# A change to a kernel

A Trainium2 kernel in raw Bass. Each change is traced through the code before it is run; then its result is given, and at the end why.

## The inputs

The reference program's inputs, by name, type and shape:

~~~text
x: float32 [6250, 256]
src: int32 [106250]
dst: int32 [106250]
edge_attr_64: float32 [106250, 64]
L0_gnn_W: float32 [256, 512]
L0_gnn_b: float32 [256]
L1_gnn_W: float32 [256, 256]
L1_gnn_W_e: float32 [64, 256]
L1_gnn_att_src: float32 [8, 32]
L1_gnn_att_dst: float32 [8, 32]
L1_gnn_att_edge: float32 [8, 32]
L1_gnn_bias: float32 [256]
L1_gnn_gamma: float32 [256]
L1_gnn_beta: float32 [256]
~~~

## The kernel

This version passes the check below. Parts that the changes do not touch are left out, as marked.

~~~python
import concourse.bass as bass
from concourse import mybir
from contextlib import ExitStack
P = 128
N, D, E, EDIM = 6250, 256, 106250, 64
HEADS = 8
C = D // HEADS
GROUP = 16
GROUPS = -(-E // (P * GROUP))
TILES = GROUP * GROUPS
BLOCKS = -(-N // P)
CHUNKS = 7
ROWS = CHUNKS * P
ACC = BLOCKS * P + P
XROW = D + HEADS
WIDE = XROW + HEADS
FULL, LEFT = E // P, E % P
BIG = 1.0e30
LN_EPS = 1.0e-5
fp32 = mybir.dt.float32
i32 = mybir.dt.int32
ALU = mybir.AluOpType
ACT = mybir.ActivationFunctionType
AX = mybir.AxisListType
ENGINE = mybir.EngineType
def wait(engine, semaphore, value):
    if isinstance(value, int) and value <= 0:
        return
    engine.wait_ge(semaphore, value)
class Order:
    def __init__(self, engine, semaphore, start):
        self.engine, self.semaphore, self.start, self.steps = engine, semaphore, start, 0
    def did(self, instruction):
        instruction.then_inc(self.semaphore, 1)
        self.steps += 1
    def settle(self):
        wait(self.engine, self.semaphore, self.start + self.steps)
def cols(start, size):
    return bass.ds(start, size) if not isinstance(start, int) else slice(start, start + size)
def tile_bases(nc, base_row, engine, first_tile):
    _, values = nc.values_load_multi_w_load_instructions(
        base_row[0:1, cols(first_tile, GROUP)], engines=(engine,), min_val=0, max_val=N,
        skip_runtime_bounds_check_because="they are node numbers, at most N for the padding")
    return values
def gnn_kernel(nc, x, src, dst, edge_attr, w0, b0, w1, w_e, att_src, att_dst, att_edge, bias, gamma, beta, out):
    ctx = ExitStack()
    with ctx:
        def sb(name, shape, dt=fp32):
            return ctx.enter_context(nc.sbuf_tensor(name, shape, dt))
        def sem(name):
            return ctx.enter_context(nc.semaphore(name))
        z_dram = nc.dram_tensor("z_dram", (BLOCKS * P, D), fp32).ap()
        x1_dram = nc.dram_tensor("x1_dram", (BLOCKS * P, D), fp32).ap()
        xp_dram = nc.dram_tensor("xp_dram", (BLOCKS * P, XROW), fp32).ap()
        adst_dram = nc.dram_tensor("adst_dram", (ACC, HEADS), fp32).ap()
        cut_dram = nc.dram_tensor("cut_dram", (ROWS * P,), fp32)
        PS = [ctx.enter_context(nc.psum_tensor(f"bank{i}", [P, 512], fp32)) for i in range(8)]
        acc = sb("acc", [P, 3, ACC])
        srcT = sb("srcT", [P, ROWS], i32)
        relT = sb("relT", [P, ROWS])
        base_row = sb("base_row", [1, ROWS], i32)
        a_edge = sb("a_edge", [P, TILES * HEADS])
        ident = sb("ident", [P, P])
        iota = sb("iota", [P, P])
        head_of = sb("head_of", [P, HEADS])
        tile_of = sb("tile_of", [P, GROUP])
        head_row = sb("head_row", [HEADS, P])
        spread = sb("spread", [P, 3, P])
        region = sb("region", [P, 4 * GROUP * XROW])
        taken = [0]
        def carve(*shape):
            size = 1
            for n in shape:
                size *= n
            v = region[:, taken[0]:taken[0] + size]
            taken[0] += size
            if len(shape) == 2:
                v = v.rearrange("p (a b) -> p a b", a=shape[0])
            if len(shape) == 3:
                v = v.rearrange("p (a b c) -> p a b c", a=shape[0], b=shape[1])
            return v
# ... lines 82 to 85 left out
        v_edge = carve(2 * HEADS)
        ones = carve(P)
        rdeg = carve(BLOCKS)
        contB = carve(ROWS)
        shared = taken[0]
        dcur = carve(CHUNKS, P)
        dprev = carve(CHUNKS, P)
        srcf = carve(CHUNKS, P)
        diff = carve(CHUNKS, P)
        cut = carve(CHUNKS, P)
        rel = carve(CHUNKS, P)
        cont = carve(CHUNKS)
        w0_in = carve(2, 2 * D)
        w1_in = carve(2, D)
        we_in = carve(D)
        att_b = carve(3, D)
        prod = carve(3, D)
        d_i = sb("d_i", [P, 3, CHUNKS * P], i32) if False else None
        ints = region[:, taken[0]:taken[0] + 3 * ROWS].bitcast(i32).rearrange("p (a c e) -> p a c e", a=3, c=CHUNKS)
        taken[0] += 3 * ROWS
        assert taken[0] <= 4 * GROUP * XROW, taken[0]
        with ExitStack() as phase:
            blank = phase.enter_context(nc.semaphore("index_blank"))
            loaded = phase.enter_context(nc.semaphore("index_loaded"))
            weights = phase.enter_context(nc.semaphore("weights_loaded"))
            made = phase.enter_context(nc.semaphore("constants_made"))
            cast = phase.enter_context(nc.semaphore("vector_steps"))
            turned = phase.enter_context(nc.semaphore("indices_turned"))
            wturned = phase.enter_context(nc.semaphore("weights_turned"))
            stored = phase.enter_context(nc.semaphore("cuts_stored"))
            maskt = phase.enter_context(nc.semaphore("masks_turned"))
            block = phase.enter_context(nc.Block())
            SRC, CUR, PREV = range(3)
            CASTS, WEIGHTS_READY = 6, 0
            @block.gpsimd
            def _(pool):
                nc.gpsimd.memset(ints[:, SRC, :, :], 0)
                nc.gpsimd.memset(ints[:, CUR, :, :], N)
                nc.gpsimd.memset(ints[:, PREV, :, :], N).then_inc(blank, 1)
                pool.wait_ge(blank, 1)
                nc.gpsimd.memset(ints[0:1, PREV, 0, 0:1], -1).then_inc(blank, 1)
                nc.gpsimd.memset(ones, 1.0)
                nc.gpsimd.memset(v_edge, 0.0)
                nc.gpsimd.iota(iota[:, :], [[1, P]], base=0, channel_multiplier=0,
                               allow_small_or_imprecise_dtypes=True)
                nc.gpsimd.memset(ident[:, :], 0.0).then_inc(made, 1)
                pool.wait_ge(made, 1)
                nc.gpsimd.affine_select(out=ident[:, :], in_=ident[:, :], compare_op=ALU.not_equal, fill=1.0,
                                        base=0, pattern=[[-1, P]], channel_multiplier=1).then_inc(made, 1)
                nc.gpsimd.memset(acc[:, :, :], 0.0).then_inc(made, 1)
            @block.sync
            def _(sp):
                sp.wait_ge(blank, 2)
                whole = 6 * P * P
                rest = FULL - 6 * P
                def rows(first, n):
                    return n * P
                for which, array in ((SRC, src), (CUR, dst)):
                    sp.dma_start(ints[:, which, 0:6, :], array[0:whole].rearrange("(c t e) -> t c e", c=6, e=P)).then_inc(loaded, 16)
                    sp.dma_start(ints[0:rest, which, 6, :], array[whole:FULL * P].rearrange("(t e) -> t e", e=P)).then_inc(loaded, 16)
                    sp.dma_start(ints[rest:rest + 1, which, 6, 0:LEFT], array[FULL * P:E].rearrange("(t e) -> t e", t=1)).then_inc(loaded, 16)
                sp.dma_start(ints[0:1, PREV, 0, 1:P], dst[0:P - 1].rearrange("(t e) -> t e", t=1)).then_inc(loaded, 16)
                sp.dma_start(ints[1:P, PREV, 0, :], dst[P - 1:P - 1 + (P - 1) * P].rearrange("(t e) -> t e", e=P)).then_inc(loaded, 16)
                sp.dma_start(ints[:, PREV, 1:6, :], dst[P * P - 1:whole - 1].rearrange("(c t e) -> t c e", c=5, e=P)).then_inc(loaded, 16)
                sp.dma_start(ints[0:rest, PREV, 6, :], dst[whole - 1:FULL * P - 1].rearrange("(t e) -> t e", e=P)).then_inc(loaded, 16)
                sp.dma_start(ints[rest:rest + 1, PREV, 6, 0:LEFT + 1], dst[FULL * P - 1:E].rearrange("(t e) -> t e", t=1)).then_inc(loaded, 16)
                sp.wait_ge(cast, CASTS)
                sp.dma_start(cut_dram.ap().rearrange("(c t e) -> t c e", c=CHUNKS, e=P), cut).then_inc(stored, 16)
                sp.wait_ge(stored, 16)
            @block.scalar
            def _(act):
                act.dma_start(w0_in, w0.rearrange("(k p) i -> p k i", p=P)).then_inc(weights, 16)
                act.dma_start(w1_in, w1.rearrange("(k p) o -> p k o", p=P)).then_inc(weights, 16)
                act.dma_start(we_in[0:EDIM, :], w_e[:, :]).then_inc(weights, 16)
                act.dma_start(we_in[EDIM:2 * EDIM, :], w_e[:, :]).then_inc(weights, 16)
                for n, att in enumerate((att_src, att_dst, att_edge)):
                    act.dma_start(att_b[:, n, :], att.rearrange("h c -> (h c)").partition_broadcast(P)).then_inc(weights, 16)
                act.dma_start(b0_all, b0.partition_broadcast(P)).then_inc(weights, 16)
                act.wait_ge(turned, 1)
                for n in range(2):
                    width = 4 * P if n == 0 else 3 * P
                    nc.scalar.copy(relT[:, 4 * P * n:4 * P * n + width], PS[n][:, 0:width])
                    nc.scalar.copy(srcT[:, 4 * P * n:4 * P * n + width], PS[2 + n][:, 0:width])
                    nc.scalar.copy(contB[:, 4 * P * n:4 * P * n + width], PS[4 + n][:, 0:width])
                    nc.scalar.copy(base_row[0:1, 4 * P * n:4 * P * n + width], PS[6 + n][0:1, 0:width])
                act.drain().then_inc(maskt, 1)
                act.wait_ge(wturned, 1)
                nc.scalar.copy(w_self[:, :, :].rearrange("p a b -> p (a b)"), PS[0][:, :])
                nc.scalar.copy(w_agg[:, :, :].rearrange("p a b -> p (a b)"), PS[1][:, :])
                nc.scalar.copy(head_row[:, :], PS[2][0:HEADS, 0:P])
            @block.vector
            def _(dve):
                order = Order(dve, cast, 0)
                dve.wait_ge(loaded, 16 * 11)
                order.did(nc.vector.tensor_copy(srcf, ints[:, SRC, :, :]))
                order.did(nc.vector.tensor_copy(dcur, ints[:, CUR, :, :]))
                order.did(nc.vector.tensor_copy(dprev, ints[:, PREV, :, :]))
                order.settle()
                order.did(nc.vector.tensor_tensor(rel, dcur, dcur[:, :, 0:1].to_broadcast([P, CHUNKS, P]), ALU.subtract))
                order.did(nc.vector.tensor_tensor(diff, dcur, dprev, ALU.subtract))
                order.settle()
                order.did(nc.vector.tensor_scalar(cut, diff, -BIG, None, ALU.mult))
                assert order.steps == CASTS
                order.did(nc.vector.tensor_scalar(cont, diff[:, :, 0], -1.0, 1.0, ALU.mult, ALU.add))
                dve.wait_ge(made, 2)
                th = ident[:, :].rearrange("p (t h) -> p t h", h=HEADS)
                order.did(nc.vector.tensor_reduce(head_of[:, :], th.rearrange("p t h -> p h t"), AX.X, ALU.add))
                order.did(nc.vector.tensor_reduce(tile_of[:, :], th, AX.X, ALU.add))
                order.settle()
                for k in range(2):
                    order.did(nc.vector.tensor_copy(spread[:, k, :].rearrange("p (h c) -> p h c", c=C),
                                                    head_of[:, 4 * k:4 * k + 4].unsqueeze(2).to_broadcast([P, 4, C])))
                order.did(nc.vector.tensor_copy(spread[:, 2, 0:HEADS], head_of[:, :]))
                order.did(nc.vector.memset(spread[:, 2, HEADS:P], 0.0))
                dve.wait_ge(weights, 16 * 8)
                for n in range(2):
                    order.did(nc.vector.tensor_copy(w_wide[:, :, 0:D], w1_in) if n == 0 else
                              nc.vector.tensor_tensor(prod[:, 2, :], we_in, att_b[:, 2, :], ALU.mult))
                for n in range(2):
                    for k in range(2):
                        order.settle()
                        order.did(nc.vector.tensor_tensor(prod[:, k, :], w1_in[:, k, :], att_b[:, n, :], ALU.mult))
                        order.settle()
                        order.did(nc.vector.tensor_reduce(w_wide[:, k, D + HEADS * n:D + HEADS * (n + 1)],
                                                          prod[:, k, :].rearrange("p (h c) -> p h c", c=C), AX.X, ALU.add))
                for n in range(2):
                    half = slice(EDIM * n, EDIM * (n + 1))
                    order.did(nc.vector.tensor_reduce(v_edge[half, HEADS * n:HEADS * (n + 1)],
                                                      prod[half, 2, :].rearrange("p (h c) -> p h c", c=C), AX.X, ALU.add))
                order.settle()
            @block.tensor
            def _(pe):
                pe.wait_ge(made, 2)
                pe.wait_ge(cast, CASTS + 1)
                for c in range(CHUNKS):
                    at = slice(P * (c % 4), P * (c % 4) + P)
                    nc.tensor.transpose(PS[c // 4][:, at], rel[:, c, :], ident[:, :])
                    nc.tensor.transpose(PS[2 + c // 4][:, at], srcf[:, c, :], ident[:, :])
                    nc.tensor.matmul(PS[4 + c // 4][:, at], cont[:, c:c + 1].to_broadcast([P, P]), ident[:, :], start=True, stop=True)
                    last = nc.tensor.transpose(PS[6 + c // 4][0:1, at], dcur[:, c, 0:1], ident[:, :])
                last.then_inc(turned, 1)
                pe.wait_ge(maskt, 1)
                pe.wait_ge(weights, 16 * 8)
                pe.wait_ge(cast, CASTS + 3)
                for i in range(4):
                    for o in range(2):
                        nc.tensor.transpose(PS[i // 2][:, D * (i % 2) + P * o:D * (i % 2) + P * (o + 1)],
                                            w0_in[:, o, P * i:P * (i + 1)], ident[:, :])
                nc.tensor.transpose(PS[2][0:HEADS, 0:P], head_of[:, :], ident[:, :]).then_inc(wturned, 1)
        taken[0] = shared
        HALF = GROUP // 2
        ring = carve(2, GROUP, D)
        onehot = sb("onehot", [P, 2 * GROUP, P])
        edge_in = carve(2, GROUP * EDIM)
        edgeT = carve(2, 512)
        x_in = carve(2, D)
        xT = carve(2, D)
        z_out = carve(2, D)
        idx = sb("idx", [P, 4, GROUP], i32)
        assert taken[0] <= 4 * GROUP * XROW, taken[0]
        AGG = PS[0:4]
        TE, AE, ZB = PS[4:6], PS[6], PS[7]
        last_rows = N - (BLOCKS - 1) * P
        with ExitStack() as phase:
            def psem(name):
                return phase.enter_context(nc.semaphore(name))
# ... lines 252 to 269 left out
            def pairs(engine, body):
                for u in range(2):
                    body(u, u, 0)
                with engine.Fori(1, 24) as i:
                    for u in range(2):
                        body(2 * i + u, u, i)
                for s in range(48, GROUPS):
                    body(s, s % 2, s // 2)
            def has_block(s):
                return not isinstance(s, int) or s < BLOCKS
            @block.gpsimd
            def _(pool):
                def group(s, u, i):
                    wait(pool, idx_ready, s + 1)
                    for h in range(2):
                        wait(pool, agg_ready, GROUP * (s - 2) + HALF * (h + 1))
                        pool.sem_inc(gate, 1)
                        for t in range(HALF * h, HALF * (h + 1)):
                            nc.gpsimd.indirect_dma_start(
                                out=ring[:, u, t, :], out_offset=None, in_=x[:, :],
                                in_offset=bass.IndirectOffsetOnAxis(ap=idx[:, u, t:t + 1], axis=0),
                            ).then_inc(gathered[u][h], 16)
                pairs(pool, group)
# ... lines 293 to 384 left out
            def _(act):
                def group(s, u, i):
                    bases = tile_bases(nc, base_row, ENGINE.Activation, GROUP * s)
                    for t in range(GROUP):
                        if t == 1 and has_block(s):
                            act.wait_ge(xt_ready, s + 1)
                            wait(act, z_ready, s - 1)
                            nc.scalar.copy(xT[:, u, :], ZB[:, 0:D]).then_inc(xt_copied, 1)
                        act.wait_ge(agg_ready, GROUP * s + t + 1)
                        wait(act, acc_copied, GROUP * s + t)
                        act.sem_inc(gate, 1)
                        nc.scalar.copy(acc[:, :, bass.ds(bases[t] + 1, P - 1)],
                                       AGG[t % 4][:, 0:3 * P].rearrange("p (a b) -> p a b", a=3)[:, :, 1:P]).then_inc(acc_copied, 1)
                pairs(act, group)
            @block.vector
            def _(dve):
                def build_onehot(unit_tiles, rel_cols, h):
                    nc.vector.tensor_tensor(onehot[:, HALF * h:HALF * (h + 1), :],
                                            iota[:, :].unsqueeze(1).to_broadcast([P, HALF, P]),
                                            rel_cols.unsqueeze(2).to_broadcast([P, HALF, P]), ALU.is_equal).then_inc(onehot_ready, 1)
                def group(s, u, i):
                    bases = tile_bases(nc, base_row, ENGINE.DVE, GROUP * s)
                    for t in range(GROUP):
# ... lines 408 to 412 left out
                        if t == 2 and (not isinstance(s, int) or s + 2 < GROUPS):
                            dve.wait_ge(gathered[u][1], 16 * HALF * (i + 1))
                            nc.vector.tensor_copy(idx[:, u, :], srcT[:, cols(GROUP * s + 2 * GROUP, GROUP)]).then_inc(idx_ready, 1)
                        if t == 1 or t == 5:
                            bank = t // 4
# ... lines 418 to 422 left out
                        if t == 11 and has_block(s):
                            dve.wait_ge(z_ready, s + 1)
                            wait(dve, z_stored[u], 16 * i)
                            nc.vector.tensor_tensor(z_out[:, u, :], ZB[:, D:2 * D], x_in[:, u, :], ALU.add).then_inc(zsum, 1)
                            dve.wait_ge(zsum, s + 1)
                            nc.vector.tensor_tensor(z_out[:, u, :], z_out[:, u, :], b0_all, ALU.add).then_inc(z_summed, 1)
                        if t == 14:
                            dve.wait_ge(ae_ready, s + 1)
                            nc.vector.tensor_copy(a_edge[:, cols(P * s, P)], AE[:, 0:P]).then_inc(ae_copied, 1)
                        dve.wait_ge(acc_copied, GROUP * s + t + 1)
                        wait(dve, agg_free, GROUP * s + t)
                        col = acc[:, :, bass.ds(bases[t], 1)].rearrange("p a o -> p (a o)")
                        nc.vector.scalar_tensor_tensor(
                            out=col, in0=col, scalar=contB[:, cols(GROUP * s + t, 1)],
                            in1=AGG[t % 4][:, 0:3 * P].rearrange("p (a b) -> p a b", a=3)[:, :, 0],
                            op0=ALU.mult, op1=ALU.add).then_inc(agg_free, 1)
                nc.vector.memset(x_in[:, :, :], 0.0).then_inc(xblank, 1)
                for s in range(2):
                    nc.vector.tensor_copy(idx[:, s, :], srcT[:, GROUP * s:GROUP * (s + 1)]).then_inc(idx_ready, 1)
                build_onehot(None, relT[:, 0:HALF], 0)
                pairs(dve, group)
        taken[0] = shared
        z_in, staged, y_mid, x1_new, x1T = carve(2, D), carve(2, D), carve(2, D), carve(2, D), carve(2, D)
        x_wide = carve(2, WIDE)
        stats, moments, spreads = carve(2, 6), carve(2, 2), carve(2, 4)
        DEG = PS[6]
        def skewed(engine, body, depth):
            for j in range(4):
                body(j, j % 2, lambda lag, j=j: (j - lag) // 2)
            with engine.Fori(2, 24) as i:
                for u in range(2):
                    body(2 * i + u, u, lambda lag, u=u: i + (u - lag) // 2)
            for j in range(48, BLOCKS + depth):
                body(j, j % 2, lambda lag, j=j: (j - lag) // 2)
        def inside(b):
            return not isinstance(b, int) or 0 <= b < BLOCKS
        with ExitStack() as phase:
            def psem(name):
                return phase.enter_context(nc.semaphore(name))
# ... lines 462 to 473 left out
            def _(sp):
                def step(j, u, half):
                    if inside(j):
                        wait(sp, y_made, j - 1)
                        sp.dma_start(z_in[:, u, :], z_dram[cols(j * P, P), :]).then_inc(z_loaded[u], 16)
                    if inside(j - 1):
                        sp.wait_ge(x1_ready, j)
                        sp.dma_start(x1_dram[cols((j - 1) * P, P), :], x1_new[:, 1 - u, :]).then_inc(x1_stored[1 - u], 16)
                    if inside(j - 2):
                        sp.wait_ge(wide_copied, j - 1)
                        sp.dma_start(xp_dram[cols((j - 2) * P, P), :], x_wide[:, u, 0:XROW]).then_inc(wide_stored[u], 16)
                        sp.dma_start(adst_dram[cols((j - 2) * P, P), :], x_wide[:, u, XROW:WIDE]).then_inc(wide_stored[u], 16)
                skewed(sp, step, 2)
                for p in range(2):
                    sp.wait_ge(x1_stored[p], 16 * (25 - p))
                    sp.wait_ge(wide_stored[p], 32 * (25 - p))
            @block.tensor
            def _(pe):
                for b in range(BLOCKS):
                    last = nc.tensor.matmul(DEG[:, b:b + 1], acc[0:1, 2, P * b:P * (b + 1)], ones[0:1, 0:1], start=True, stop=True)
                last.then_inc(deg_ready, 1)
                def step(j, u, half):
                    if inside(j):
                        pe.wait_ge(staged_ready, j + 1)
                        wait(pe, y_made, j - 1)
                        for k in range(2):
                            last = nc.tensor.matmul(PS[u][:, 0:D], staged[:, u, P * k:P * (k + 1)], w_agg[:, k, :],
                                                    start=(k == 0), stop=(k == 1))
                        last.then_inc(self_ready, 1)
                    if inside(j - 1):
                        pe.wait_ge(x1_ready, j)
                        wait(pe, x1t_copied, j - 2)
                        for k in range(2):
                            last = nc.tensor.transpose(PS[3 - u][:, P * k:P * (k + 1)], x1_new[:, 1 - u, P * k:P * (k + 1)], ident[:, :])
                        last.then_inc(x1t_ready, 1)
                    if inside(j - 2):
                        pe.wait_ge(x1t_copied, j - 1)
                        wait(pe, wide_copied, j - 3)
                        for k in range(2):
                            last = nc.tensor.matmul(PS[4 + u][:, 0:WIDE], x1T[:, u, P * k:P * (k + 1)], w_wide[:, k, :],
                                                    start=(k == 0), stop=(k == 1))
                        last.then_inc(wide_ready, 1)
                skewed(pe, step, 2)
            @block.scalar
            def _(act):
                def step(j, u, half):
                    if inside(j):
                        wait(act, self_ready, j - 1)
                        act.sem_inc(gate, 1)
                        nc.scalar.copy(staged[:, u, :].rearrange("p (k n) -> p k n", k=2),
                                       acc[:, 0:2, cols(j * P, P)]).then_inc(staged_ready, 1)
                    if inside(j - 1):
                        act.wait_ge(x1t_ready, j)
                        wait(act, wide_ready, j - 2)
                        nc.scalar.copy(x1T[:, 1 - u, :], PS[3 - u][:, 0:D]).then_inc(x1t_copied, 1)
                    if inside(j):
                        act.wait_ge(var_ready, j + 1)
                        nc.scalar.activation(spreads[:, u, 1:2], spreads[:, u, 0:1], ACT.Sqrt).then_inc(sd_ready, 1)
                skewed(act, step, 2)
            @block.vector
            def _(dve):
                dve.wait_ge(deg_ready, 1)
                nc.vector.tensor_scalar(rdeg, DEG[:, 0:BLOCKS], 1.0, None, ALU.max).then_inc(rdeg_steps, 1)
                dve.wait_ge(rdeg_steps, 1)
                nc.vector.reciprocal(rdeg, rdeg).then_inc(rdeg_steps, 1)
                dve.wait_ge(rdeg_steps, 2)
                def step(j, u, half):
                    if inside(j - 1):
                        v = 1 - u
                        dve.wait_ge(sd_ready, j)
                        nc.vector.reciprocal(spreads[:, v, 2:3], spreads[:, v, 1:2]).then_inc(rsd_made, 1)
                        dve.wait_ge(rsd_made, j)
                        wait(dve, x1_stored[v], 16 * half(1))
                        nc.vector.tensor_scalar(x1_new[:, v, :], y_mid[:, v, :], moments[:, v, 0:1], spreads[:, v, 2:3],
                                                ALU.subtract, ALU.mult).then_inc(x1_ready, 1)
                    if inside(j):
                        dve.wait_ge(self_ready, j + 1)
                        dve.wait_ge(z_loaded[u], 16 * (half(0) + 1))
                        nc.vector.scalar_tensor_tensor(out=y_mid[:, u, :], in0=PS[u][:, 0:D], scalar=rdeg[:, cols(j, 1)],
                                                       in1=z_in[:, u, :], op0=ALU.mult, op1=ALU.add).then_inc(y_made, 1)
                        dve.wait_ge(y_made, j + 1)
                        nc.vector.bn_stats(stats[:, u, :], y_mid[:, u, :]).then_inc(stats_made, 1)
                        dve.wait_ge(stats_made, j + 1)
                        dve.sem_inc(gate, 1)
                        nc.vector.bn_aggr(moments[:, u, :], stats[:, u, :]).then_inc(moments_made, 1)
                        dve.wait_ge(moments_made, j + 1)
                        nc.vector.tensor_scalar(spreads[:, u, 0:1], moments[:, u, 1:2], LN_EPS, None, ALU.add).then_inc(var_ready, 1)
                    if inside(j - 2):
                        dve.wait_ge(wide_ready, j - 1)
                        wait(dve, wide_stored[u], 32 * half(2))
                        nc.vector.tensor_copy(x_wide[:, u, :], PS[4 + u][:, 0:WIDE]).then_inc(wide_copied, 1)
                skewed(dve, step, 2)
        SLOTS = 4
# ... lines 567 to 583 left out
        AGG, TR, LOOK, VT, MS = PS[0:4], PS[4], PS[5], PS[6], PS[7]
        NSTEP = 13
        with ExitStack() as phase:
            def psem(name):
                return phase.enter_context(nc.semaphore(name))
# ... lines 589 to 592 left out
            hot_ready = psem("hot_ready")
# ... lines 594 to 613 left out
            def more(s, ahead=1):
                return not isinstance(s, int) or s + ahead < GROUPS
# ... lines 616 to 618 left out
            def _(pool):
                def group(s, u, i):
                    pool.wait_ge(idx_ready, s + 1)
                    wait(pool, agg_ready, GROUP * (s - 3))
                    pool.sem_inc(gate, 1)
                    for t in range(GROUP):
                        nc.gpsimd.indirect_dma_start(
                            out=rows[:, u, t, :], out_offset=None, in_=xp_dram[:, :],
                            in_offset=bass.IndirectOffsetOnAxis(ap=idx[:, u, t:t + 1], axis=0),
                        ).then_inc(gathered[u], 16)
                fours(pool, group)
            @block.sync
            def _(sp):
                def fetch(q, p):
                    bases = tile_bases(nc, base_row, ENGINE.SP, GROUP * q)
                    wait(sp, below_ready, q - 1)
                    for t in range(GROUP):
                        sp.dma_start(windows[:, p, t, :], adst_dram[bass.ds(bases[t], P), :]).then_inc(fetched[p], 16)
                    sp.dma_start(cuts[:, p, :], bass.AP(tensor=cut_dram, offset=q * (GROUP * P),
                                                        ap=[[P, GROUP], [0, HEADS], [1, P + 1]])).then_inc(fetched[p], 16)
                def group(s, u, i):
                    if more(s):
                        fetch(s + 1, (u + 1) % 2)
                fetch(0, 0)
                fours(sp, group)
            FETCHES = 16 * (GROUP + 1)
# ... lines 645 to 706 left out
            def _(act):
                def front(q, k):
                    if k in (2, 4, 6, 8):
                        g = k // 2 - 1
                        act.wait_ge(tr_ready, 4 * q + g + 1)
                        wait(act, looked_up, 4 * q + g - 1)
                        nc.scalar.copy(hotT[:, g % 2, :], TR[:, :]).then_inc(tr_copied, 1)
                    if k == 14:
                        act.wait_ge(below_ready, q + 1)
                        nc.scalar.activation(powers[:, :], below[:, :], ACT.Exp).then_inc(powers_ready, 1)
                def group(s, u, i):
                    bases = tile_bases(nc, base_row, ENGINE.Activation, GROUP * s)
                    for t in range(GROUP):
                        if more(s):
                            front(s + 1, t)
                        act.wait_ge(agg_ready, GROUP * s + t + 1)
                        wait(act, acc_copied, GROUP * s + t)
                        act.sem_inc(gate, 1)
                        nc.scalar.copy(acc[:, :, bass.ds(bases[t] + 1, P - 1)],
                                       AGG[t % 4][:, 0:3 * P].rearrange("p (a b) -> p a b", a=3)[:, :, 1:P]).then_inc(acc_copied, 1)
                for k in range(GROUP):
                    front(0, k)
                fours(act, group)
            @block.vector
            def _(dve):
# ... lines 732 to 789 left out
                def weigh(s, u, p, g):
                    v = rows[:, u, 4 * g:4 * (g + 1), 0:D].rearrange("p t (h c) -> p t h c", c=C)
                    w = weight[:, p, 4 * HEADS * g:4 * HEADS * (g + 1)].rearrange("p (t h) -> p t h", h=HEADS)
                    nc.vector.tensor_tensor(v, v, w.unsqueeze(3).to_broadcast([P, 4, HEADS, C]), ALU.mult).then_inc(weighted, 1)
                def group(s, u, i):
                    p = u % 2
# ... lines 796 to 800 left out
                    if more(s, 4):
                        nc.vector.tensor_copy(idx[:, u, :], srcT[:, cols(GROUP * s + 4 * GROUP, GROUP)]).then_inc(idx_ready, 1)
                    weigh(s, u, p, 1)
                    for t in range(GROUP):
# ... lines 805 to 812 left out
                        wait(dve, agg_free, GROUP * s + t)
                        nc.vector.tensor_tensor(col, col, fac, ALU.mult).then_inc(scaled, 1)
                        dve.wait_ge(acc_copied, GROUP * s + t + 1)
                        dve.wait_ge(scaled, GROUP * s + t + 1)
                        nc.vector.tensor_tensor(col, col, now, ALU.add).then_inc(agg_free, 1)
                    if more(s):
                        assert order.steps == NSTEP, order.steps
                nc.vector.memset(running[:, 0:1], -BIG).then_inc(steps, 1)
                dve.wait_ge(steps, 1)
                for r in range(4):
                    nc.vector.tensor_copy(idx[:, r, :], srcT[:, GROUP * r:GROUP * (r + 1)]).then_inc(idx_ready, 1)
                order = Order(dve, steps, 1)
                for k in range(GROUP):
                    front(0, 0, 0, k, order, FETCHES, 16 * GROUP)
                assert order.steps == NSTEP
                fours(dve, group)
        taken[0] = 0
        x1_in, staged3 = carve(2, D), carve(2, 3 * P)
        x1_bias, x1_beta, y1, t1, g1, y2, result = (carve(2, D) for _ in range(7))
        bias_all, gamma_all, beta_all = carve(D), carve(D), carve(D)
        stats, moments, spreads = carve(2, 6), carve(2, 2), carve(2, 4)
        stats2, moments2, spreads2 = carve(2, 6), carve(2, 2), carve(2, 4)
        rden = carve(2, HEADS)
        with ExitStack() as phase:
            def psem(name):
                return phase.enter_context(nc.semaphore(name))
            vectors = psem("vectors_loaded")
            x1_loaded = [psem(f"x1_loaded{p}") for p in range(2)]
            staged_ready, sums_turned = psem("sums_staged"), psem("sums_turned")
            x1_added = psem("x1_added")
# ... lines 843 to 852 left out
            def _(sp):
                for v, a in ((bias_all, bias), (gamma_all, gamma), (beta_all, beta)):
                    sp.dma_start(v, a.partition_broadcast(P)).then_inc(vectors, 16)
                def step(j, u, half):
                    if inside(j):
                        wait(sp, x1_added, j - 1)
                        sp.dma_start(x1_in[:, u, :], x1_dram[cols(j * P, P), :]).then_inc(x1_loaded[u], 16)
                    if inside(j - 3):
                        sp.wait_ge(result_made, j - 2)
                        n = last_rows if isinstance(j, int) and j - 3 == BLOCKS - 1 else P
                        sp.dma_start(out[cols((j - 3) * P, n), :], result[0:n, 1 - u, :]).then_inc(stored[1 - u], 16)
                skewed(sp, step, 3)
                for p in range(2):
                    sp.wait_ge(stored[p], 16 * (25 - p))
            @block.gpsimd
            def _(pool):
                pool.wait_ge(vectors, 48)
                def step(j, u, half):
                    if inside(j):
                        pool.wait_ge(x1_loaded[u], 16 * (half(0) + 1))
                        wait(pool, y2_made, j - 1)
                        nc.gpsimd.tensor_tensor(x1_bias[:, u, :], x1_in[:, u, :], bias_all, ALU.add)
                        nc.gpsimd.tensor_tensor(x1_beta[:, u, :], x1_in[:, u, :], beta_all, ALU.add).then_inc(x1_added, 1)
                    if inside(j - 1):
                        pool.wait_ge(t1_made, j)
                        wait(pool, y2_made, j - 2)
                        nc.gpsimd.tensor_tensor(g1[:, 1 - u, :], t1[:, 1 - u, :], gamma_all, ALU.mult).then_inc(g1_made, 1)
                skewed(pool, step, 3)
            @block.tensor
            def _(pe):
                def step(j, u, half):
                    if inside(j):
                        pe.wait_ge(staged_ready, j + 1)
                        wait(pe, y1_made, j - 1)
                        for k in range(3):
                            last = nc.tensor.transpose(PS[u][:, P * k:P * (k + 1)], staged3[:, u, P * k:P * (k + 1)], ident[:, :])
                        last.then_inc(sums_turned, 1)
                skewed(pe, step, 3)
            @block.scalar
            def _(act):
                def step(j, u, half):
                    if inside(j):
                        wait(act, sums_turned, j - 1)
                        act.sem_inc(gate, 1)
                        nc.scalar.copy(staged3[:, u, :].rearrange("p (k n) -> p k n", k=3),
                                       acc[:, :, cols(j * P, P)]).then_inc(staged_ready, 1)
                    if inside(j):
                        act.wait_ge(var1_ready, j + 1)
                        nc.scalar.activation(spreads[:, u, 1:2], spreads[:, u, 0:1], ACT.Sqrt).then_inc(sd1_ready, 1)
                    if inside(j - 2):
                        act.wait_ge(var2_ready, j - 1)
                        nc.scalar.activation(spreads2[:, u, 1:2], spreads2[:, u, 0:1], ACT.Sqrt).then_inc(sd2_ready, 1)
                skewed(act, step, 3)
# ... lines 906 to 953 left out
_INS = ['x', 'src', 'dst', 'edge_attr_64', 'L0_gnn_W', 'L0_gnn_b', 'L1_gnn_W', 'L1_gnn_W_e', 'L1_gnn_att_src', 'L1_gnn_att_dst',
        'L1_gnn_att_edge', 'L1_gnn_bias', 'L1_gnn_gamma', 'L1_gnn_beta']
def kernel(**inputs):
# ... lines 957 to 962 left out
    for name in _INS:
        a = _np.ascontiguousarray(inputs[name])
        arrays[f"in_{name}"] = a
        args.append(nc.dram_tensor(f"in_{name}", a.shape, _mybir.dt.from_np(a.dtype), kind="ExternalInput").ap())
    args.append(nc.dram_tensor("out_0", (N, D), _mybir.dt.float32, kind="ExternalOutput").ap())
# ... lines 968 to 971 left out
~~~

## The check

Each version is built for the chip and then run in the instruction-level simulator with its race detector on. The run must end, and the outputs must be finite and agree with the reference within bounds. A version can fail by a data race, a semaphore race, a deadlock, NaN or inf, wrong values, a read of memory that it has not written, or a refusal by the build. The simulator fills memory that was never written with NaN and refuses most reads of bytes that still belong to an earlier tile. The race detector takes semaphore waits and drains, with what follows from them, as order. Queue order serves between TensorE's matmuls and transposes, except in the row-tile case below; on another engine it does not order a compute instruction's write after an earlier compute instruction's read, whatever the distance. It also counts as data races, when nothing orders them, two engines on one PSUM bank and 32-partition quadrant, reads included; two matmuls from different row tiles of one tiling mode into one bank and quadrant; and two Pool instructions in which different Q7 cores both read or both write the same 16 partitions, the cores being counted from each operand's start partition. A wait on an engine's compute instruction covers its earlier compute instructions. Most reads of SBUF or PSUM bytes last written under another tensor's name are refused, padding included.

## Change 1, to the kernel above

~~~diff
--- before.py
+++ after.py
@@ -53,12 +53,14 @@
         x1_dram = nc.dram_tensor("x1_dram", (BLOCKS * P, D), fp32).ap()
         xp_dram = nc.dram_tensor("xp_dram", (BLOCKS * P, XROW), fp32).ap()
         adst_dram = nc.dram_tensor("adst_dram", (ACC, HEADS), fp32).ap()
+        max_dram = nc.dram_tensor("max_dram", (ACC, HEADS), fp32).ap()
         cut_dram = nc.dram_tensor("cut_dram", (ROWS * P,), fp32)
         PS = [ctx.enter_context(nc.psum_tensor(f"bank{i}", [P, 512], fp32)) for i in range(8)]
         acc = sb("acc", [P, 3, ACC])
         srcT = sb("srcT", [P, ROWS], i32)
         relT = sb("relT", [P, ROWS])
         base_row = sb("base_row", [1, ROWS], i32)
+        flag = sb("flag", [1, 1], i32)
         a_edge = sb("a_edge", [P, TILES * HEADS])
         ident = sb("ident", [P, P])
         iota = sb("iota", [P, P])
@@ -95,6 +97,8 @@
         cut = carve(CHUNKS, P)
         rel = carve(CHUNKS, P)
         cont = carve(CHUNKS)
+        jumps = carve(CHUNKS, P)
+        jumped, jumps_all = carve(1), carve(1)
         w0_in = carve(2, 2 * D)
         w1_in = carve(2, D)
         we_in = carve(D)
@@ -113,6 +117,7 @@
             turned = phase.enter_context(nc.semaphore("indices_turned"))
             wturned = phase.enter_context(nc.semaphore("weights_turned"))
             stored = phase.enter_context(nc.semaphore("cuts_stored"))
+            flagged = phase.enter_context(nc.semaphore("jumps_summed"))
             maskt = phase.enter_context(nc.semaphore("masks_turned"))
             block = phase.enter_context(nc.Block())
             SRC, CUR, PREV = range(3)
@@ -187,6 +192,9 @@
                 order.did(nc.vector.tensor_scalar(cut, diff, -BIG, None, ALU.mult))
                 assert order.steps == CASTS
                 order.did(nc.vector.tensor_scalar(cont, diff[:, :, 0], -1.0, 1.0, ALU.mult, ALU.add))
+                order.did(nc.vector.scalar_tensor_tensor(out=jumps, in0=diff, scalar=-1.0, in1=diff, op0=ALU.add, op1=ALU.mult))
+                order.settle()
+                order.did(nc.vector.tensor_reduce(jumped, jumps.rearrange("p c e -> p (c e)"), AX.X, ALU.add))
                 dve.wait_ge(made, 2)
                 th = ident[:, :].rearrange("p (t h) -> p t h", h=HEADS)
                 order.did(nc.vector.tensor_reduce(head_of[:, :], th.rearrange("p t h -> p h t"), AX.X, ALU.add))
@@ -212,6 +220,11 @@
                     half = slice(EDIM * n, EDIM * (n + 1))
                     order.did(nc.vector.tensor_reduce(v_edge[half, HEADS * n:HEADS * (n + 1)],
                                                       prod[half, 2, :].rearrange("p (h c) -> p h c", c=C), AX.X, ALU.add))
+                dve.wait_ge(flagged, 1)
+                order.did(nc.vector.tensor_scalar(jumps_all[0:1, :], PS[7][0:1, 0:1], 1.0, None,
+                                                  ALU.min))
+                order.settle()
+                order.did(nc.vector.tensor_copy(flag[:, :], jumps_all[0:1, :]))
                 order.settle()
             @block.tensor
             def _(pe):
@@ -225,8 +238,10 @@
                     last = nc.tensor.transpose(PS[6 + c // 4][0:1, at], dcur[:, c, 0:1], ident[:, :])
                 last.then_inc(turned, 1)
                 pe.wait_ge(maskt, 1)
+                pe.wait_ge(cast, CASTS + 3)
+                nc.tensor.matmul(PS[7][0:1, 0:1], jumped, ones[:, 0:1], start=True, stop=True).then_inc(flagged, 1)
                 pe.wait_ge(weights, 16 * 8)
-                pe.wait_ge(cast, CASTS + 3)
+                pe.wait_ge(cast, CASTS + 4)
                 for i in range(4):
                     for o in range(2):
                         nc.tensor.transpose(PS[i // 2][:, D * (i % 2) + P * o:D * (i % 2) + P * (o + 1)],
@@ -441,6 +456,104 @@
                     nc.vector.tensor_copy(idx[:, s, :], srcT[:, GROUP * s:GROUP * (s + 1)]).then_inc(idx_ready, 1)
                 build_onehot(None, relT[:, 0:HALF], 0)
                 pairs(dve, group)
+        SPAN = 400
+        SPANS = ACC // SPAN
+        assert SPANS * SPAN == ACC
+        BASES = 4 * P
+        class General:
+            def __init__(self, phase, name, carve):
+                def psem(what):
+                    return phase.enter_context(nc.semaphore(f"{name}_{what}"))
+                self.nodes, self.hot, self.row = carve(ACC), carve(ACC), carve(XROW)
+                spare = onehot[:, :, :].rearrange("p t n -> p (t n)")
+                self.bases_f, self.dst_of, self.unit = spare[0:1, 0:ROWS], spare[:, ROWS:2 * ROWS], spare[:, 2 * ROWS:2 * ROWS + P]
+                self.spare = spare[:, 2 * ROWS + P:]
+                self.iota_ready, self.bases_ready, self.bases_spread = psem("nodes_ready"), psem("bases_ready"), psem("bases_spread")
+                self.prepared = psem("prepared")
+                self.indexed, self.loaded = psem("tile_indexed"), psem("tile_loaded")
+                self.hot_ready, self.summed, self.added = psem("hot_ready"), psem("tile_summed"), psem("sums_added")
+                self.steps = psem("vector_steps")
+                self.gates = {what: psem(f"{what}_gate") for what in ("pool", "vector")}
+            def number_nodes(self):
+                nc.gpsimd.iota(self.nodes, [[1, ACC]], base=0, channel_multiplier=0,
+                               allow_small_or_imprecise_dtypes=True).then_inc(self.iota_ready, 1)
+            def spread_bases(self, pe):
+                pe.wait_ge(self.bases_ready, 1)
+                for n in range(0, ROWS, BASES):
+                    width = min(BASES, ROWS - n)
+                    last = nc.tensor.matmul(PS[n // BASES][:, 0:width], self.unit[0:1, 0:P], self.bases_f[:, n:n + width],
+                                            start=True, stop=True)
+                last.then_inc(self.bases_spread, 1)
+            def prepare(self, dve):
+                nc.vector.memset(acc[:, :, :], 0.0)
+                nc.vector.memset(self.unit, 1.0)
+                nc.vector.tensor_copy(self.bases_f, base_row[0:1, :]).then_inc(self.bases_ready, 1)
+                dve.wait_ge(self.bases_spread, 1)
+                for n in range(0, ROWS, BASES):
+                    width = min(BASES, ROWS - n)
+                    nc.vector.tensor_tensor(self.dst_of[:, n:n + width], relT[:, n:n + width], PS[n // BASES][:, 0:width],
+                                            ALU.add).then_inc(self.prepared, 1)
+                dve.wait_ge(self.prepared, 2)
+                dve.sem_inc(self.added, 2)
+                dve.wait_ge(self.iota_ready, 1)
+            def index_tile(self, dve, t):
+                dve.sem_inc(self.gates["vector"], 1)
+                nc.vector.tensor_copy(idx[:, 0, 0:1], srcT[:, cols(t, 1)])
+                nc.vector.tensor_copy(idx[:, 0, 1:2], self.dst_of[:, cols(t, 1)]).then_inc(self.indexed, 1)
+            def gather(self, pool, target, table, which, semaphore):
+                pool.sem_inc(self.gates["pool"], 1)
+                nc.gpsimd.indirect_dma_start(
+                    out=target, out_offset=None, in_=table,
+                    in_offset=bass.IndirectOffsetOnAxis(ap=idx[:, 0, which:which + 1], axis=0)).then_inc(semaphore, 16)
+            def mark_nodes(self, dve, t):
+                nc.vector.tensor_scalar(self.hot, self.nodes, self.dst_of[:, cols(t, 1)], None, ALU.is_equal).then_inc(self.hot_ready, 1)
+            def sum_tile(self, pe, t, counts):
+                pe.wait_ge(self.hot_ready, t + 1)
+                for c in range(SPANS):
+                    pe.wait_ge(self.added, SPANS * t + c + 1)
+                    hot = self.hot[:, SPAN * c:SPAN * (c + 1)]
+                    banks = PS[3 * (c % 2):3 * (c % 2) + 3]
+                    for k in range(2):
+                        nc.tensor.matmul(banks[k][:, 0:SPAN], self.row[:, P * k:P * (k + 1)], hot, start=True, stop=True)
+                    nc.tensor.matmul(banks[2][0:HEADS, 0:SPAN], counts, hot, start=True, stop=True).then_inc(self.summed, 1)
+            def add_tile(self, dve, t):
+                dve.wait_ge(self.added, SPANS * t + 2)
+                for c in range(SPANS):
+                    dve.wait_ge(self.summed, SPANS * t + c + 1)
+                    at = slice(SPAN * c, SPAN * (c + 1))
+                    banks = PS[3 * (c % 2):3 * (c % 2) + 3]
+                    for k in range(2):
+                        nc.vector.tensor_tensor(acc[:, k, at], acc[:, k, at], banks[k][:, 0:SPAN], ALU.add)
+                    nc.vector.tensor_tensor(acc[0:HEADS, 2, at], acc[0:HEADS, 2, at], banks[2][0:HEADS, 0:SPAN],
+                                            ALU.add).then_inc(self.added, 1)
+        def is_general(engine):
+            return engine.value_load(flag[0:1, 0:1], min_val=0, max_val=1)
+        taken[0] = shared
+        with ExitStack() as phase:
+            g = General(phase, "general0", carve)
+            block = phase.enter_context(nc.Block())
+            @block.gpsimd
+            def _(pool):
+                with pool.If(is_general(pool) != 0):
+                    g.number_nodes()
+                    with pool.Fori(0, TILES) as t:
+                        pool.wait_ge(g.indexed, t + 1)
+                        g.gather(pool, g.row[:, 0:D], x[:, :], 0, g.loaded)
+            @block.tensor
+            def _(pe):
+                with pe.If(is_general(pe) != 0):
+                    g.spread_bases(pe)
+                    with pe.Fori(0, TILES) as t:
+                        pe.wait_ge(g.loaded, 16 * t + 16)
+                        g.sum_tile(pe, t, g.unit[:, 0:HEADS])
+            @block.vector
+            def _(dve):
+                with dve.If(is_general(dve) != 0):
+                    g.prepare(dve)
+                    with dve.Fori(0, TILES) as t:
+                        g.index_tile(dve, t)
+                        g.mark_nodes(dve, t)
+                        g.add_tile(dve, t)
         taken[0] = shared
         z_in, staged, y_mid, x1_new, x1T = carve(2, D), carve(2, D), carve(2, D), carve(2, D), carve(2, D)
         x_wide = carve(2, WIDE)
@@ -827,6 +940,111 @@
                 assert order.steps == NSTEP
                 fours(dve, group)
         taken[0] = 0
+        with ExitStack() as phase:
+            g = General(phase, "general1", carve)
+            at_dst, mixed, best, m_new, m_old = (carve(HEADS) for _ in range(5))
+            found = carve(HEADS + 1)
+            diagonal = carve(HEADS + 1, P)
+            masked = carve(HEADS, P)
+            unlike = carve(P)
+            lowest = carve(ACC // P * HEADS)
+            exps = carve(HEADS)
+            def psem(name):
+                return phase.enter_context(nc.semaphore(name))
+            logits_made, rows_spread = psem("general1_logits_made"), psem("general1_rows_spread")
+            table_blank, table_stored = psem("general1_lowest_made"), psem("general1_table_stored")
+            maxima_loaded, maxima_made, maxima_stored = psem("general1_maxima_loaded"), psem("general1_maxima_made"), psem("general1_maxima_stored")
+            below_made, exps_made, weighed = psem("general1_below_made"), psem("general1_exps_made"), psem("general1_weighed")
+            steps = g.steps
+            block = phase.enter_context(nc.Block())
+            @block.gpsimd
+            def _(pool):
+                with pool.If(is_general(pool) != 0):
+                    g.number_nodes()
+                    pool.wait_ge(table_blank, 1)
+                    pool.dma_start(max_dram[:, :].rearrange("(p k) h -> p (k h)", p=P), lowest).then_inc(table_stored, 16)
+                    pool.wait_ge(table_stored, 16)
+                    with pool.Fori(0, TILES) as t:
+                        pool.wait_ge(g.indexed, t + 1)
+                        g.gather(pool, g.row, xp_dram[:, :], 0, g.loaded)
+                        g.gather(pool, at_dst, adst_dram[:, :], 1, g.loaded)
+                        g.gather(pool, m_old, max_dram[:, :], 1, maxima_loaded)
+                        pool.wait_ge(maxima_made, t + 1)
+                        pool.sem_inc(g.gates["pool"], 1)
+                        nc.gpsimd.indirect_dma_start(
+                            out=max_dram[:, :], out_offset=bass.IndirectOffsetOnAxis(ap=idx[:, 0, 1:2], axis=0),
+                            in_=m_new, in_offset=None).then_inc(maxima_stored, 16)
+                        pool.wait_ge(maxima_stored, 16 * t + 16)
+                    with pool.Fori(0, TILES) as t:
+                        pool.wait_ge(g.indexed, t + (TILES + 1))
+                        g.gather(pool, g.row, xp_dram[:, :], 0, g.loaded)
+                        g.gather(pool, m_old, max_dram[:, :], 1, maxima_loaded)
+            @block.tensor
+            def _(pe):
+                with pe.If(is_general(pe) != 0):
+                    g.spread_bases(pe)
+                    with pe.Fori(0, TILES) as t:
+                        pe.wait_ge(logits_made, t + 1)
+                        for n in range(2):
+                            nc.tensor.matmul(PS[n][:, :], g.unit, diagonal[:, 4 * n:4 * n + 4, :].rearrange("p h e -> p (h e)"),
+                                             start=True, stop=True)
+                        nc.tensor.matmul(PS[2][:, 0:P], g.unit, diagonal[:, HEADS, :], start=True, stop=True).then_inc(rows_spread, 1)
+                    with pe.Fori(0, TILES) as t:
+                        pe.wait_ge(weighed, t + 1)
+                        g.sum_tile(pe, t, exps)
+            @block.scalar
+            def _(act):
+                with act.If(is_general(act) != 0):
+                    with act.Fori(0, TILES) as t:
+                        act.wait_ge(below_made, t + 1)
+                        nc.scalar.activation(exps, mixed, ACT.Exp).then_inc(exps_made, 1)
+            @block.vector
+            def _(dve):
+                with dve.If(is_general(dve) != 0):
+                    nc.vector.memset(lowest, -BIG).then_inc(table_blank, 1)
+                    g.prepare(dve)
+                    with dve.Fori(0, TILES) as t:
+                        order = Order(dve, steps, 7 * t)
+                        g.index_tile(dve, t)
+                        dve.wait_ge(g.loaded, 32 * t + 32)
+                        mine = a_edge[:, cols(HEADS * t, HEADS)]
+                        order.did(nc.vector.tensor_tensor(mixed, at_dst, mine, ALU.add))
+                        order.settle()
+                        order.did(nc.vector.tensor_tensor(mixed, mixed, g.row[:, D:XROW], ALU.add))
+                        order.settle()
+                        order.did(nc.vector.scalar_tensor_tensor(out=found[:, 0:HEADS], in0=mixed, scalar=0.2, in1=mixed,
+                                                                 op0=ALU.mult, op1=ALU.max))
+                        order.did(nc.vector.tensor_copy(found[:, HEADS:HEADS + 1], g.dst_of[:, cols(t, 1)]))
+                        order.settle()
+                        dve.sem_inc(g.gates["vector"], 1)
+                        nc.vector.tensor_copy(mine, found[:, 0:HEADS])
+                        nc.vector.tensor_tensor(diagonal, ident[:, :].unsqueeze(1).to_broadcast([P, HEADS + 1, P]),
+                                                found.unsqueeze(2).to_broadcast([P, HEADS + 1, P]), ALU.mult).then_inc(logits_made, 1)
+                        dve.wait_ge(rows_spread, t + 1)
+                        order.did(nc.vector.tensor_scalar(unlike, PS[2][:, 0:P], found[:, HEADS:HEADS + 1], -BIG, ALU.not_equal, ALU.mult))
+                        order.settle()
+                        for n in range(2):
+                            last = nc.vector.tensor_tensor(masked[:, 4 * n:4 * n + 4, :], PS[n][:, :].rearrange("p (h e) -> p h e", h=4),
+                                                           unlike.unsqueeze(1).to_broadcast([P, 4, P]), ALU.add)
+                        order.did(last)
+                        order.settle()
+                        order.did(nc.vector.tensor_reduce(best, masked, AX.X, ALU.max))
+                        order.settle()
+                        dve.wait_ge(maxima_loaded, 16 * t + 16)
+                        nc.vector.tensor_tensor(m_new, best, m_old, ALU.max).then_inc(maxima_made, 1)
+                        dve.wait_ge(maxima_stored, 16 * t + 16)
+                        assert order.steps == 7
+                    with dve.Fori(0, TILES) as t:
+                        g.index_tile(dve, t)
+                        dve.wait_ge(maxima_loaded, 16 * t + 16 * (TILES + 1))
+                        nc.vector.tensor_tensor(mixed, a_edge[:, cols(HEADS * t, HEADS)], m_old, ALU.subtract).then_inc(below_made, 1)
+                        g.mark_nodes(dve, t)
+                        dve.wait_ge(exps_made, t + 1)
+                        dve.wait_ge(g.loaded, 16 * t + (32 * TILES + 16))
+                        heads = g.row[:, 0:D].rearrange("p (h c) -> p h c", c=C)
+                        nc.vector.tensor_tensor(heads, heads, exps.unsqueeze(2).to_broadcast([P, HEADS, C]), ALU.mult).then_inc(weighed, 1)
+                        g.add_tile(dve, t)
+        taken[0] = 0
         x1_in, staged3 = carve(2, D), carve(2, 3 * P)
         x1_bias, x1_beta, y1, t1, g1, y2, result = (carve(2, D) for _ in range(7))
         bias_all, gamma_all, beta_all = carve(D), carve(D), carve(D)
~~~

### Trace

1. Hunks in order.
- `max_dram` (DRAM, ACC×HEADS) and `flag` (SBUF [1,1] int32) are added.
- `jumps`, `jumped`, `jumps_all` are carved from `region` (896+2 columns).
- Semaphore `flagged` is added.
- On Vector, a `scalar_tensor_tensor` and a `tensor_reduce` go in after `cont`, both counted on `cast`. The tail reads `PS[7]` and writes `jumps_all`, then `flag`.
- On Tensor, a 1×1 matmul into `PS[7]` follows `maskt`, and the later wait moves to `CASTS + 4`.
- `General` and a guarded block come after phase 2 (`acc`, `onehot`, `idx`, PS[0:6]).
- A second guarded block comes before the last phase (region from 0, `max_dram`, `a_edge`, PS[0:6]).

2. Does the carve still fit? The hidden lines carve `w_self`, `w_agg`, `w_wide` and `b0_all`. From their uses these are 512+512+544+256=1824 columns, if nothing else is there. Adding 16+128+49+896 gives `shared`≈2913. Six arrays of 896 bring 8289, `cont` 8296, the new parts 9194, weights and products (1024+512+256+768+768) 12522, and `ints` 15210. The limit is 4·16·264=16896, so the assert holds.

3. Do the `General` objects fit in `region`? ACC=49·128+128=6400. The first takes 6400+6400+264=13064 above 2913, which is 15977. The second takes 13064 plus 40+9+1152+1024+128+400+8=15825. Both are under 16896. Their `onehot` view holds 32·128=4096 columns and uses 2·896+128=1920. SPANS=6400/400=16, so that assert is exact.

4. SBUF total: printed tensors are `acc` 76800, `region` 67584, three index arrays 10752, `a_edge` 832·32=26624, the small constants 3168, `onehot` 16384 and `idx` 256 bytes: 201568 per partition. The Trainium skill gives about 208 KiB (212992) usable. The allocations of lines 567 to 583 are left out, so the total cannot be closed. The growth is one 4-byte `flag`, at most a small pad.

5. Do the `cast` counts still match? Steps 1 to 6 are unchanged, so `sp.wait_ge(cast, CASTS)` still means `cut`. Step 7 is `cont`, 8 `jumps`, 9 `jumped`, 10 `head_of`, 11 `tile_of`. The matmul waits for 9, which is `jumped`. The transposes wait for 10, and the only product they need is `head_of`. Formerly 9 was `tile_of`, one later than necessary, so the new value is enough. `assert order.steps == CASTS` precedes the additions.

6. Are the two new Vector steps ordered on their inputs? `diff` was step 5, and `order.settle()` before `cut` already waited for it. `jumps` is written at step 8, and the settle at 8 comes before the reduce. `in0=diff` and `in1=diff` start in the same quadrant, and the immediate -1.0 is legal. `jumped` has 128 written rows.

7. Does the matmul meet anyone in PS[7]? Earlier PS[7] row 0 is written by `nc.tensor.transpose(PS[6 + c // 4][0:1, at], ...)` and read by Scalar's copy into `base_row`. `act.drain().then_inc(maskt, 1)` follows that copy, and Tensor takes `pe.wait_ge(maskt, 1)` first. After it, Scalar touches PS[0:3] only. Vector reads PS[7] after `dve.wait_ge(flagged, 1)`. `ones` was set by Pool ahead of the `made` increments, and `pe.wait_ge(made, 2)` covers it. The matmul starts with `start=True`, so no old sum enters.

8. Could Vector's new wait close a cycle? `flagged` needs `maskt`, Scalar's copies, `turned`, then `cast` 7 and `made` 2. It also needs `cast` 9. All of these increments are issued by Vector well before the `flagged` wait. `wturned` needs `weights` and `cast` 10, likewise earlier. There is no loop.

9. What lands in `flag`? A term is diff·(diff−1), zero for 0 or 1 and positive otherwise. Index 0 compares with -1, so dst[0]=0 gives diff 1. E=830·128+10, `rest`=62, and PREV row 62 takes eleven entries, ending with dst[E-1] at column 10. There CUR is N, so the difference is 6250−6249=1. Beyond it N−N=0.

10. Do the check's destinations step by 0 or 1 only? The passing code uses `cont` = 1−diff as a factor and `cut` = −BIG·diff as a mask. A jump of 2 at a tile start would give a factor of −1 on the carried column, and a negative diff a positive mask. With E = 17·N and the reference matched, sorted destinations covering every node are strongly indicated, though the data are not printed. Then the sum is exactly 0, `min` with 1 gives 0, and `flag` is 0.

11. Is `flag` settled before it is loaded? `jumps_all` is written, settled, copied to `flag`, and settled again before the Vector body ends. The block then closes, as it does for `base_row`, which Scalar writes there and later blocks load into registers. Bytes and name agree: [0:1, 0:1] of `flag`, int32. The range 0 to 1 matches `min_val=0, max_val=1`.

12. What runs with `flag` 0? Each engine in the two new blocks loads the value and steps over its `If` body. Nothing writes `acc`, `idx`, `onehot`, `region` or one of the kernel's own semaphores there. In particular `nc.vector.memset(acc...)` sits inside `prepare`, called only under `dve.If`. `acc` from both fast phases survives. `max_dram` is never read.

13. The skipped bodies must still be accepted by the build. Matmul outputs: `[P,512]`, `[P,384]`, `[P,128]`, `[P,400]`, `[8,400]`, each at most one bank. Pool touches no PSUM: `iota`, a DMA and indirect DMAs only. VectorE inputs: one PSUM operand each (`PS[n//BASES]`, `banks[k]`, `PS[n]`, `PS[2]`). Dynamic columns use `cols`, as `contB` and `a_edge` do already. `max_dram` as `"(p k) h -> p (k h)"` gives [128,400], the shape of `lowest`. `tensor_scalar(unlike, ..., found pointer, -BIG, ...)` mixes a pointer with an immediate; the skill's same-dtype rule concerns two pointers.

14. Inside the bodies, does something break if they ran? The counts are consistent: `added` starts at 2 and each tile adds 16, so tile t span c waits 16t+c+1, two spans behind, matching the two bank triples PS[0:3] and PS[3:6]. Vector's seven `order` steps agree with `7 * t`. On the expected input these are not executed.

15. Forecast. The executed change is a small sum, one matmul, two Vector writes and skipped branches. The riskiest new access is the 1×1 matmul into PS[7] after Scalar's reads, closed by the `drain` behind `maskt`. What remains open is builder behaviour for `value_load` and `If` on Tensor, Pool, Scalar and Vector, the hidden SBUF remainder, and the unprinted destination data. A pass is expected.

Verdict before the run: it passes the check (chance of passing: 77 in 100).

### Result

The version passed the check.

## Why change 1 passed

A near version failed with a data race:

~~~text
RaceCondition: Single-core race (core 0)
READ(head_of) without proper synchronization with prior op WRITE(head_of) which is DVE instruction #10, but this READ is only synchronized with DVE instructions through #9.
Prior Instruction I-123 : DVE TensorReduce wait:S[constants_made]>=2 out=[dt.float32@head_of_set:[[8, 128], [1, 8]]] in=[dt.float32@ident_set:[[128, 128], [1, 8], [8, 16]]] op=AluOpType.add axis=AxisListType.X  update:S[vector_steps]++1
[cut]
~~~

From that version to this one:

~~~diff
--- before.py
+++ after.py
@@ -242,5 +242,5 @@
                 nc.tensor.matmul(PS[7][0:1, 0:1], jumped, ones[:, 0:1], start=True, stop=True).then_inc(flagged, 1)
                 pe.wait_ge(weights, 16 * 8)
-                pe.wait_ge(cast, CASTS + 3)
+                pe.wait_ge(cast, CASTS + 4)
                 for i in range(4):
                     for o in range(2):
~~~

The easiest place to break is Tensor's transpose of `head_of` in the first block. Vector counts its steps on `cast` (`vector_steps`): three copies, `rel`, `diff` and `cut` make 6, `cont` 7. This change inserts `jumps` as 8 and `jumped` as 9, so the `head_of` reduction moves from 8 to 10. A semaphore wait covers increments by number, so the wait must move with them. `pe.wait_ge(cast, CASTS + 4)`, with `CASTS` 6, asks for 10.

The near version kept `CASTS + 3`, which is 9. Its message says the READ of `head_of` is "only synchronized with DVE instructions through #9", while the WRITE is "DVE instruction #10", a TensorReduce that updates `vector_steps`. That is the pair in `nc.tensor.transpose(PS[2][0:HEADS, 0:P], head_of[:, :], ident[:, :])`. The differing line is that wait. In the earlier kernel 9 was `tile_of`, one past `head_of`, so `CASTS + 3` sufficed.

The new 1×1 matmul keeps `CASTS + 3` correctly: it needs `jumped`, step 9. Its other risk, Scalar's reads of `PS[7]`, is closed by `act.drain().then_inc(maskt, 1)` and `pe.wait_ge(maskt, 1)`. The rule comes from the check's statement on semaphore order and the message; the counts come from the code.

On a chip. No chip run of this version is shown, and a pass in the simulator leaves that open.

The trace in hindsight. The forecast was right. Step 5 decided it: it recounted `cast` to 10 for `head_of` and matched it to the raised wait, the very line the near version lacks. Step 8 is false in one detail: the `made` increments are Pool's, and those of `turned` and `maskt` are Tensor's and Scalar's, so Vector does not issue all of them; Pool waits only on its own `blank` and `made` there, so its conclusion of no loop stands. Steps 2 and 4 rested on left-out allocations; the pass shows the version builds, so the space doubts and the builder's acceptance of `value_load` and `If` are settled. Step 10 guessed the destinations from E = 17·N. The pass does not show whether `flag` was 0, so step 12's skipping and step 14's bodies are not shown by this result.

To carry over. When counted steps are inserted on one engine, recount every other engine's wait on that semaphore: each must reach the new number of the write it needs, and two waits that once shared a value may need different ones.
